# A change to a kernel

A Trainium2 kernel in raw Bass. Each change is traced through the code before it is run; then its result is given, and at the end why.

## The inputs

The reference program's inputs, by name, type and shape:

~~~text
x: float32 [4, 1024, 512]
ctx_1024: float32 [4, 64, 512]
fside_Bx16xSxS2_0: float32 [4, 16, 1024, 64]
L0_xattn_wq: float32 [512, 1024]
L0_xattn_bq: float32 [1024]
L0_xattn_wk: float32 [512, 1024]
L0_xattn_bk: float32 [1024]
L0_xattn_wv: float32 [512, 1024]
L0_xattn_bv: float32 [1024]
L0_xattn_wo: float32 [1024, 512]
L0_xattn_bo: float32 [512]
L0_xattn_ln_g: float32 [512]
L0_xattn_ln_b: float32 [512]
L1_xattn_ln1_g: float32 [512]
L1_xattn_ln1_b: float32 [512]
L1_xattn_ln2_g: float32 [512]
L1_xattn_ln2_b: float32 [512]
L1_xattn_ln3_g: float32 [512]
L1_xattn_ln3_b: float32 [512]
L1_xattn_a1_wq: float32 [512, 512]
L1_xattn_a1_wk: float32 [512, 512]
L1_xattn_a1_wv: float32 [512, 512]
L1_xattn_a1_wo: float32 [512, 512]
L1_xattn_a1_bo: float32 [512]
L1_xattn_a2_wq: float32 [512, 512]
L1_xattn_a2_wk: float32 [512, 512]
L1_xattn_a2_wv: float32 [512, 512]
L1_xattn_a2_wo: float32 [512, 512]
L1_xattn_a2_bo: float32 [512]
L1_xattn_ff_w1: float32 [512, 4096]
L1_xattn_ff_b1: float32 [4096]
L1_xattn_ff_w2: float32 [2048, 512]
L1_xattn_ff_b2: float32 [512]
L1_xattn_d_q1: float32 [1]
L1_xattn_d_k1: float32 [1]
L1_xattn_d_v1: float32 [1]
L1_xattn_d_w1: float32 [1]
L1_xattn_d_q2: float32 [1]
L1_xattn_d_k2: float32 [1]
L1_xattn_d_v2: float32 [1]
L1_xattn_d_w2: float32 [1]
~~~

## The kernel

This version passes the check below. Parts that the changes do not touch are left out, as marked.

~~~python
from contextlib import ExitStack
import concourse.bass as bass
from concourse import mybir
F32 = mybir.dt.float32
F32R = mybir.dt.float32r
BF16 = mybir.dt.bfloat16
FP16 = mybir.dt.float16
ALU = mybir.AluOpType
ACT = mybir.ActivationFunctionType
AX = mybir.AxisListType.X
P = 128
B, S, D = 4, 1024, 512
# ... lines 13 to 15 left out
CH = 512
NC = S // CH
NT = CH // P
KT = D // P
# ... lines 20 to 22 left out
FT = FF // P
# ... lines 24 to 96 left out
    return key[1] in MIXED or key in FIRST
def block_order():
# ... lines 99 to 102 left out
        for i, key in enumerate(first):
            slot[key] = (1, 0, 2)[i % 3]
        for key in later:
            slot[key] = 1 if key[1] == "q2" else 0
        order += first + later
    landed, count = {}, [0] * 3
    for key in order:
        count[slot[key]] += 16 if split_on_chip(key) else 32
        landed[key] = count[slot[key]]
    return order, slot, landed
# ... lines 113 to 124 left out
def bank_fills():
# ... lines 126 to 132 left out
    for b in range(B):
        for n in range(NC * b, NC * b + NC):
# ... lines 135 to 138 left out
            fills += [("h1T", n, k, k) for k in range(KT)]
            fills += [("q1", n, m, (4, 5, 0, 1)[m]) for m in range(HG)]
            fills += [("k1", n, m, 2 + m) for m in range(HG)]
            fills += [("v1", n, t, t) for t in range(NT)]
        for n in range(NC * b, NC * b + NC):
            fills += [("s1", n, u, 2 * ((u + n) % 2)) for u in range(UNITS)]
            fills += [("p1T", n, u, 4) for u in range(UNITS)]
            fills += [("a1", n, hg, 5) for hg in range(HG)]
            fills += [("o1", n, t, t % 2) for t in range(NT)]
            fills += [("h2T", n, k, 2 + k) for k in range(KT)]
            fills += [("q2", n, m, m) for m in range(HG)]
            for t in range(NT):
                fills += [("s2", n, t, (4, 2)[t % 2]), ("p2T", n, t, 0), ("a2", n, t, 1)]
            fills += [("o2", n, t, (4, 5, 2, 3)[t]) for t in range(NT)]
            fills += [("h3T", n, k, ((0, 1, 4, 5), (4, 5, 0, 1))[n % NC][k]) for k in range(KT)]
    for n in range(CHUNKS):
        fills += [("f", n, k, 6 + k % 2) for k in range(NF)]
    place, count = {}, [0] * 8
    for *key, bank in fills:
        place[tuple(key)] = (bank, count[bank])
        count[bank] += 1
    return place
FILL = bank_fills()
ORDER = {key: n for n, key in enumerate(FILL)}
EARLY_CONSTS = ("L0_xattn_bk", "L0_xattn_bq", "L0_xattn_bv")
N_CONST = 6 + 7 + 8
SPLITS = ["k0a", "k0b", "v0a", "v0b", "o0a", "o0b", "k2", "v2"]
RAWS = ["k0a", "k0b", "q0a", "q0b", "v0a", "v0b", "o0a", "o0b", "k2", "v2"]
N_RAW = 3
SPLIT_END = {"k0a": ("k0", 1), "k0b": ("k0", 3), "v0a": ("v0", 1), "v0b": ("v0", 3), "o0a": ("N", 3, 1, 1),
             "o0b": ("N", 7, 1, 1), "k2": ("k2", 1), "v2": ("v2", 1)}
# ... lines 170 to 175 stand in the diff
        self.sem = sem
        self.value = {key: by * (n + 1) for n, key in enumerate(keys)}
    def at(self, key):
        return self.value[key]
def build(nc, a, out):
    ctx = ExitStack()
    with ctx:
        def sb(name, shape, dt=F32):
            return ctx.enter_context(nc.sbuf_tensor(name, shape, dt))
        def sem(name):
            return ctx.enter_context(nc.semaphore(name))
        def signal(name, keys, by=1):
            return Signal(sem(name), keys, by)
        def scope(items):
            with ExitStack() as s:
                return [s.enter_context(nc.sbuf_tensor(n, sh, dt)) for n, sh, dt in items]
        def dram(name, shape, dt=F32):
            return nc.dram_tensor(name, shape, dt, kind="Internal").ap()
        kept = dram("kept", (6, 2, P, 2048))
        mixed = dram("mixed", (16, P, 2048))
        pieces = dram("pieces", (PIECES, 2, P, 1024))
        crows = dram("crows", (B, P, H * SC))
        k2s = dram("k2s", (P, HG, B * SC), BF16)
        v2s = dram("v2s", (B * SC, D), BF16)
        rows = {n: sb(f"row_{n}", [P, a[n].shape[0]]) for n in
                ("L0_xattn_bo", "L0_xattn_ln_g", "L0_xattn_ln_b", "L1_xattn_a1_bo", "L1_xattn_a2_bo", "L1_xattn_ff_b2")}
        cols = {n: sb(f"col_{n}", [P, a[n].shape[0] // P]) for n in
                ("L0_xattn_bq", "L0_xattn_bk", "L0_xattn_bv", "L1_xattn_ln1_g", "L1_xattn_ln1_b", "L1_xattn_ln2_g",
                 "L1_xattn_ln2_b", "L1_xattn_ln3_g", "L1_xattn_ln3_b", "L1_xattn_ff_b1")}
        deltas = ("L1_xattn_d_q1", "L1_xattn_d_k1", "L1_xattn_d_v1", "L1_xattn_d_w1",
                  "L1_xattn_d_q2", "L1_xattn_d_k2", "L1_xattn_d_v2", "L1_xattn_d_w2")
        delta = sb("delta", [P, 8])
        inv = sb("inv", [P, 8])
        scale = sb("scale", [P, 2])
# ... lines 210 to 231 left out
        (bq_hi, bq_lo, raw0, raw1, raw2, ps_hi0, ps_hi1, ps_lo0, ps_lo1, ctx_sb, ctxT_hi, ctxT_lo, k0_hi, k0_lo, v0_hi, v0_lo,
         wq_hi, wq_lo, st0, st1, st2, st3, crow_all) = scope(
            [(f"bq_{part}", [P, PAIRS, P], F32R) for part in ("hi", "lo")] + [(f"raw{i}", [P, 4, 512], F32) for i in range(N_RAW)]
            + [(f"ps_hi{i}", [P, 4, 512], F32R) for i in range(2)] + [(f"ps_lo{i}", [P, 4, 512], F32R) for i in range(2)]
            + [("ctx_sb", [P, 2, D], F32), ("ctxT_hi", [P, KT, B * SC], F32R), ("ctxT_lo", [P, KT, B * SC], F32R)]
            + [(f"{n}0_{part}", [P, PAIRS, B * SC], F32R) for n in "kv" for part in ("hi", "lo")]
            + [(f"wq_{part}", [P, PAIRS, D], F32R) for part in ("hi", "lo")]
# ... lines 239 to 247 left out
        ht_hi = sb("ht_hi", [P, KT, CH], F32R)
        ht_lo = sb("ht_lo", [P, KT, CH], F32R)
        h3_hi = sb("h3_hi", [P, KT, CH], F32R)
        h3_lo = sb("h3_lo", [P, KT, CH], F32R)
# ... lines 252 to 286 left out
        psum = ctx.enter_context(nc.psum_tensor("psum", [P, 8, 512], F32))
# ... lines 288 to 311 left out
        prep_kept = sem("prep_kept")
        raw_piece_loaded = [signal(f"raw_piece_loaded{i}", [v for v in range(PIECES) if PIECE_SLOT[0, v] == i], 16)
                            for i in range(F_RING)]
        piece_hi_done = signal("piece_hi_done", range(PIECES))
        piece_lo_done = signal("piece_lo_done", range(PIECES))
        piece_kept = [signal(f"piece_kept{i}", [v for v in range(PIECES) if PIECE_SLOT[0, v] == i], 32) for i in range(F_RING)]
        x_loaded = [signal(f"x_loaded{i}", [n for n in chunks if n % 3 == i], 16) for i in range(3)]
        out_stored = [signal(f"out_stored{i}", [n for n in chunks if n % 3 == i], 16) for i in range(3)]
        w_loaded = [sem(f"w_loaded{i}") for i in range(3)]
        f_loaded = [sem(f"f_loaded{i}") for i in range(F_RING + 1)]
        fbias_loaded = [sem(f"fbias_loaded{i}") for i in range(3)]
        batch_loaded = signal("batch_loaded", range(B), 7 * 16)
        q1_turned_loaded = signal("q1_turned_loaded", range(CHUNKS), 32)
        p0_used = signal("p0_used", [(n, i) for n in chunks for i in range(NT)])
        w1T_used = signal("w1T_used", [(n, g) for n in chunks for g in range(UNITS // 4) if g % 4 < 3])
        xhi_done = signal("xhi_done", [(n, k) for n in chunks for k in range(KT)])
        fbias_ready = signal("fbias_ready", [(n, i) for n in chunks for i in range(STEPS0)])
        s0_ready = signal("s0_ready", [(n, i) for n in chunks for i in range(STEPS0)])
        e0_done = signal("e0_done", [(n, i) for n in chunks for i in range(STEPS0)])
        sum0_ready = signal("sum0_ready", [(n, i) for n in chunks for i in range(STEPS0)])
        p0_ready = signal("p0_ready", [(n, i) for n in chunks for i in range(STEPS0)])
        phi_done = signal("phi_done", [(n, i) for n in chunks for i in range(STEPS0)])
        batches = [range(NC * b, NC * b + NC) for b in range(B)]
        norms = [(j, n, t) for ns in batches for order in (NORM_ORDER, [(j, t) for j in (2, 3) for t in range(NT)])
                 for n in ns for j, t in order]
        var_ready = signal("var_ready", norms)
        rstd_ready = signal("rstd_ready", norms)
        z_keys = [(j, n, t) for ns in batches for part in ((1,), (2, 3)) for n in ns for j in part for t in range(NT)]
        z_ready = signal("z_ready", z_keys)
        bias_added = signal("bias_added", [key for ns in batches for part in (("bo",), ("a1_bo", "a2_bo", "ff_b2"))
                                           for n in ns for key in [(row, n) for row in part]])
        hi_done = signal("hi_done", [key for ns in batches for keys in (
            [[("h1T", n, k) for k in range(KT)] for n in ns],
            [[("a1", n, hg) for hg in range(HG)] + [("h2T", n, k) for k in range(KT)]
             + [("a2", n, t) for t in range(NT)] + [("h3T", n, k) for k in range(KT)] for n in ns]) for ks in keys for key in ks])
        rounded = signal("rounded", [key for ns in batches for keys in (
            [[(kind, n, m) for kind in ("q1", "k1", "v1") for m in range(4)] for n in ns],
            [[("q2", n, m) for m in range(4)] for n in ns]) for ks in keys for key in ks])
        units = [(n, u) for n in chunks for u in range(UNITS)]
        exp1_done = signal("exp1_done", units)
        den_ready = signal("den_ready", [(n, g) for n in chunks for g in range(UNITS // 2)])
        rec_ready = signal("rec_ready", [(n, g) for n in chunks for g in range(UNITS // 2)])
        w1_ready = signal("w1_ready", units)
        e2_done = signal("e2_done", [(n, t) for n in chunks for t in range(NT)])
        sum2_ready = signal("sum2_ready", [(n, t) for n in chunks for t in range(NT)])
        scaled2 = signal("scaled2", [(n, t) for n in chunks for t in range(NT)])
        w2_ready = signal("w2_ready", [(n, t) for n in chunks for t in range(NT)])
        up_steps = [(n, j, i) for n in chunks for j in range(4) for i in range(4)]
        gelu_done = signal("gelu_done", [(n, j) for n in chunks for j in range(4)])
        u_hi_done = signal("u_hi_done", up_steps)
        u_lo_done = signal("u_lo_done", up_steps)
        step = sem("step")
        def bank_of(key):
            return FILL[key][0]
        def bank(i):
            return psum[:, i, :]
        def wait_filled(eng, key):
            i, n = FILL[key]
            eng.wait_ge(filled[i], n + 1)
        def wait_emptied(eng, key):
            i, n = FILL[key]
            eng.wait_ge(emptied[i], n + 1)
        def wait_block(eng, key):
            eng.wait_ge(w_loaded[SLOT[key]], LANDED[key])
        def wait_block_used(eng, key):
            n, name = key
            if name == "N0":
                eng.wait_ge(p0_used.sem, p0_used.at((n, NT - 1)))
            else:
# ... lines 381 to 422 left out
        def _(sp):
# ... lines 424 to 450 left out
            for n in EARLY_CONSTS:
                sp.dma_start(cols[n][:], a[n].rearrange("(m p) -> p m", p=P), allow_slow_non_contiguous=True
# ... lines 453 to 459 left out
            for n, t in cols.items():
# ... lines 461 to 699 left out
        def _(pool):
# ... lines 701 to 711 left out
            def prep_low_part(name, k):
                if k == 0:
                    pool.wait_ge(prep_hi_done.sem, prep_hi_done.at(name))
                ins = pool.tensor_tensor(prep_lo[:, k, :], prep_raw[:, k, :], prep_hi[:, k, :].bitcast(F32), ALU.subtract)
# ... lines 716 to 730 left out
            def add_bias(n, bias):
                xc = x[:, n % 3 * NT:n % 3 * NT + NT, :]
                row = rows[bias][:].rearrange("p (o d) -> p o d", o=1).broadcast_to((P, NT, D))
                pool.tensor_tensor(xc, xc, row, ALU.add).then_inc(bias_added.sem, 1)
            def add_bias_half(n, bias, half):
                xc = x[:, n % 3 * NT + 2 * half:n % 3 * NT + 2 * half + 2, :]
                row = rows[bias][:].rearrange("p (o d) -> p o d", o=1).broadcast_to((P, 2, D))
                ins = pool.tensor_tensor(xc, xc, row, ALU.add)
                if half == 1:
                    ins.then_inc(bias_added.sem, 1)
            def add_crow(n, i):
# ... lines 742 to 745 left out
                pool.tensor_tensor(f, f, crow[:, 512 * half:512 * half + 512], ALU.add).then_inc(fbias_ready.sem, 1)
            def cross(n):
# ... lines 748 to 757 left out
                for i in range(STEPS0 + 2):
                    m = i - 2
                    if m >= 0:
# ... lines 761 to 764 left out
                        pool.tensor_tensor(e, e, r, ALU.mult).then_inc(p0_ready.sem, 1)
# ... lines 766 to 799 left out
            def scale_unit(n, u):
                if u % 2 == 0:
                    at = slice(u % 8, u % 8 + 2)
                    pool.wait_ge(exp1_done.sem, exp1_done.at((n, u + 1)))
                    pool.tensor_scalar(den1[:, at], sum1[:, at], delta[:, 3:4], None, ALU.mult).then_inc(den_ready.sem, 1)
# ... lines 805 to 810 left out
                pool.tensor_scalar(w1b[u % NH][:], e1[u % NE][:], rec1[:, u % 8:u % 8 + 1], HALF,
                                   ALU.mult, ALU.add).then_inc(w1_ready.sem, 1)
# ... lines 813 to 839 left out
            def middle(n):
# ... lines 841 to 853 left out
                for s in range(2 * NT + 1):
                    host(2 * NT + 2 + s)
                    t = s - 1
                    if 0 <= t < NT:
# ... lines 858 to 861 left out
                        pool.tensor_tensor(e, e, r, ALU.mult).then_inc(scaled2.sem, 1)
# ... lines 863 to 866 left out
                        pool.tensor_scalar(w2b[t % 2][:], e.rearrange("p h s -> p (h s)"), 1.0, HALF, ALU.mult, ALU.add
# ... lines 868 to 889 left out
        def _(act):
# ... lines 891 to 896 left out
            def shift_pairs(kind, q, hi, bias, factor):
                key = (kind, q)
                wait_filled(act, key)
                for m in (2 * q, 2 * q + 1):
                    part = bank(bank_of(key))[:, 256 * (m % 2):256 * (m % 2) + 256]
                    act.activation(hi[:, m, :], part, ACT.Identity, bias=bias[:, m:m + 1], scale=factor)
                    ins = act.activation(part, part, ACT.Identity, bias=bias[:, m:m + 1], scale=factor)
# ... lines 904 to 921 left out
            def round_up(key, buf, inv_delta, before):
# ... lines 923 to 926 left out
                act.activation(buf, bank(i), ACT.Identity, bias=rounder[:], scale=inv_delta).then_inc(emptied[i], 1)
# ... lines 928 to 941 left out
            for i in range(8):
                key = ("crow", i // 2, i % 2)
                wait_filled(act, key)
                act.activation(of_head(crow_all[:], i // 2, i % 2), by_batch(bank(bank_of(key))), ACT.Copy, scale=0.5
# ... lines 946 to 948 left out
            for q in range(4):
                shift_pairs("v0", q, v0_hi, cols["L0_xattn_bv"], 1.0)
            split_high("o0a")
            split_high("o0b")
            for j in range(KT):
                copy_rows_M(1, j)
            for m in range(4):
                copy_rows_N(m)
            split_high("k2")
            for m in range(4, PAIRS):
                copy_rows_N(m)
            split_high("v2")
            act.wait_ge(consts_ready, 1)
            for i in range(2):
                round_up(("k2", i), pq[i], inv[:, 5:6], None)
            for i in range(2):
                round_up(("v2", i), pq[i], inv[:, 6:7], (kv2_rounded.sem, kv2_rounded.at(("k2", i))))
            def prep_high(name):
                p = PREP.index(name)
                act.wait_ge(prep_loaded.sem, prep_loaded.at(name))
                if p > 0:
                    wait_prep_kept(act, PREP[p - 1])
                act.activation(prep_hi[:], prep_raw[:], ACT.Copy).then_inc(prep_hi_done.sem, 1)
            def affine(key, hi, view=lambda v: v, **kw):
                i = bank_of(key)
                wait_filled(act, key)
                act.activation(hi, view(bank(i)), ACT.Identity, **kw)
                act.activation(bank(i), bank(i), ACT.Identity, **kw).then_inc(hi_done.sem, 1)
            def block_high(key, first=0, last=3):
                s = SLOT[key]
                if first == 0:
                    wait_block(act, key)
                act.activation(w_hi[s][:, first:last + 1, :], w_mixed[s][:, first:last + 1, :], ACT.Copy
# ... lines 982 to 988 stand in the diff
                round_up(key, qt[r % 2][:], inv_delta, (rounded.sem, r - 1) if r >= 2 else None)
            def piece_high(v):
                r = PIECE_SLOT[0, v]
                act.wait_ge(raw_piece_loaded[r].sem, raw_piece_loaded[r].at(v))
                act.activation(fw_hi[r][:], unsplit[r][:], ACT.Copy).then_inc(piece_hi_done.sem, 1)
            def feed(n, plan, i):
                if n == 0:
                    for v in pieces_due(plan, LAG_HIGH, i):
                        piece_high(v)
                for k in steps_due(plan, LAG_HIGH, i):
                    kind, j, m = F_STEPS[k]
                    if kind == "a":
                        if m == 0 and (j > 0 or n > 0):
                            wait_filled(act, ("f", n if j else n - 1, F_AT["d", j - 1 if j else 3, 3]))
                        wait_emptied(act, ("f", n, k))
                        act.activation(u_hi[:, m, :], gate[:, m, :], ACT.Copy).then_inc(u_hi_done.sem, 1)
                for k in steps_due(plan, 1, i):
                    kind, j, m = F_STEPS[k]
                    if kind == "g":
                        key = ("f", n, k)
                        wait_filled(act, key)
                        if j > 0 or n > 0:
                            act.wait_ge(u_lo_done.sem, u_lo_done.at((n, j - 1, m) if j else (n - 1, 3, m)))
                        act.activation(gate[:, m, :], bank(bank_of(key)), ACT.Identity,
                                       bias=cols["L1_xattn_ff_b1"][:, FT + 4 * j + m:FT + 4 * j + m + 1]
                                       ).then_inc(emptied[bank_of(key)], 1)
                        if m == 3:
                            wait_emptied(act, ("f", n, k - 1))
                            wait_emptied(act, key)
                            act.activation(gate[:], gate[:], ACT.Gelu).then_inc(gelu_done.sem, 1)
            def cross(n):
# ... lines 1020 to 1023 left out
                for k in range(KT):
                    wait_filled(act, ("xT", n, k))
                    act.activation(ht_hi[:, k, :], bank(bank_of(("xT", n, k))), ACT.Copy).then_inc(xhi_done.sem, 1)
# ... lines 1027 to 1051 left out
                for s in range(A_TAIL - 1, A_TAIL + NT):
                    host(s)
                norm_T("h1T", n, "L1_xattn_ln1_g", "L1_xattn_ln1_b", ht_hi)
                host(A_TAIL + NT)
                host(A_TAIL + NT + 1)
                for i, kind in enumerate(("q1", "k1", "v1")):
                    for m in range(4):
                        quantise((kind, n, m), inv[:, i:i + 1])
                        if kind == "v1" and n % NC < NC - 1:
                            block_high((n + 1, "M0"), m, m)
            def self_attention(n):
                for s in range(S_SLOTS):
                    if s < UNITS:
                        wait_emptied(act, ("s1", n, s))
                        act.activation(e1[s % NE][:], e1[s % NE][:], ACT.Exp, bias=nb1[:, s % NE:s % NE + 1], scale=-1.0,
                                       accum_out=sum1[:, s % 8:s % 8 + 1]).then_inc(exp1_done.sem, 1)
                    if n == 0 and s == PREP_SLOTS[0] - 2:
                        prep_high("o2")
                    hg, at = divmod(s - LAG_T - 18, 16)
                    if hg >= 0 and at == 0:
                        weighted_high(n, hg)
                    if n >= 1:
                        feed(n - 1, host_plan(n - 1), first_in_S(n) + s)
                weighted_high(n, HG - 1)
            def weighted_high(n, hg):
                affine(("a1", n, hg), ht_hi[:, hg, :], scale=unit_v[:, 0:1])
            def middle(n):
                def host(s):
                    if n >= 1:
                        feed(n - 1, host_plan(n - 1), first_in_M(n) + s)
                for s in range(NT + 2):
                    host(s)
# ... lines 1084 to 1093 stand in the diff
                    if s < NT:
                        wait_emptied(act, ("s2", n, s))
                        act.activation(e2[s][:], e2[s][:], ACT.Exp, scale=scale[:, 1:2]).then_inc(e2_done.sem, 1)
                    t = s - 4
                    if t >= 0:
                        affine(("a2", n, t), ht_hi[:, :, t * P:t * P + P], lambda v: v.rearrange("p (m q) -> p m q", q=P),
                               scale=unit_v[:, 1:2])
                for s in range(3 * NT + 6, M_SLOTS + 2):
                    host(s)
                if n % NC == NC - 1 and n + 1 < CHUNKS:
                    block_high((n + 1, "M0"))
                if n >= 1:
                    wait_filled(act, ("f", n - 1, F_AT["a", 3, 3]))
                norm_T("h3T", n, "L1_xattn_ln3_g", "L1_xattn_ln3_b", h3_hi)
            for b in range(B):
                for n in range(NC * b, NC * b + NC):
                    cross(n)
                for n in range(NC * b, NC * b + NC):
                    self_attention(n)
                    middle(n)
            for k in range(NF + 2):
                feed(CHUNKS - 1, ALONE, k)
        @block.vector
        def _(dve):
            steps = [0]
            def link(ins):
                steps[0] += 1
                ins.then_inc(step, 1)
                return ins
            def landed():
                dve.wait_ge(step, steps[0])
            def restart():
                landed()
# ... lines 1127 to 1132 left out
            dve.tensor_scalar(bk8[:], cols["L0_xattn_bk"][:], DK0 ** -0.5, None, ALU.mult).then_inc(bk_ready, 1)
            dve.wait_ge(ident_ready, 3)
            dve.tensor_copy(ident16[:], ident[:])
            def emptied_bank(ins, key):
                return ins.then_inc(emptied[bank_of(key)], 1)
            def lo_part(lo, v, hi):
                return dve.tensor_tensor(lo, v, hi.bitcast(F32), ALU.subtract)
            bq = cols["L0_xattn_bq"][:].rearrange("p (m o) -> p m o", o=1).broadcast_to((P, PAIRS, P))
            link(dve.tensor_copy(bq_hi[:], bq))
            landed()
            lo_part(bq_lo[:], bq, bq_hi[:]).then_inc(bq_ready, 1)
            def low_pairs(kind, q, hi, lo):
# ... lines 1145 to 1147 left out
                emptied_bank(lo_part(lo[:, pair, :], bank(bank_of(key)).rearrange("p (m t) -> p m t", m=2), hi[:, pair, :]), key)
            def copy_rows_M(half, j):
# ... lines 1150 to 1152 left out
                for q in range(2):
                    key = ("M", half, j, q, 1)
                    wait_filled(dve, key)
                    emptied_bank(dve.tensor_copy(of_head(st[g % STAGED][:], q, 1), by_batch(bank(bank_of(key)))), key)
            def copy_rows_N(m):
                g = GROUPS.index(("N", m))
                wait_group_stored(dve, g - STAGED)
                for pair in range(2):
                    key = ("N", m, pair, 1)
                    wait_filled(dve, key)
                    emptied_bank(dve.tensor_copy(st[g % STAGED][:, 2 + pair, :], bank(bank_of(key))), key)
            def take_rounded(key, buf, dst):
                wait_emptied(dve, key)
                link(dve.tensor_scalar(dst, buf, -ROUND, Q_HIGH, ALU.add, ALU.min))
                landed()
                return dve.tensor_scalar(dst, dst, Q_LOW, None, ALU.max)
            for i in range(2):
# ... lines 1170 to 1172 left out
                emptied_bank(lo_part(ctxT_lo[:, ks, :], bank(bank_of(key)).rearrange("p (k t) -> p k t", k=2), ctxT_hi[:, ks, :]), key)
            for q in range(4):
                low_pairs("k0", q, k0_hi, k0_lo)
            for m in range(PAIRS):
                dve.wait_ge(wq_hi_done.sem, wq_hi_done.at(m))
                emptied_bank(lo_part(wq_lo[:, m, :], bank(bank_of(("wqT", m))), wq_hi[:, m, :]), ("wqT", m))
# ... lines 1179 to 1186 left out
            for i in range(2):
                dq, dk, dv, dw = (delta[:, 4 * i + j:4 * i + j + 1] for j in range(4))
                link(dve.scalar_tensor_tensor(scale[:, i:i + 1], dq, DH ** -0.5, dk, ALU.mult, ALU.mult))
                dve.tensor_tensor(unit_v[:, i:i + 1], dw, dv, ALU.mult)
            landed()
            dve.tensor_scalar(nscale[:], scale[:], -1.0, None, ALU.mult).then_inc(consts_ready, 1)
# ... lines 1193 to 1205 left out
            def quantise_turned(key, dst):
                r = rounds[0]
                rounds[0] += 1
                buf = qt[r % 2]
                wait_emptied(dve, key)
                link(dve.tensor_scalar(buf[:], buf[:], -ROUND, Q_HIGH, ALU.add, ALU.min))
                landed()
                link(dve.tensor_scalar(dst[0:64], buf[64:128, :], Q_LOW, None, ALU.max))
                landed()
                dve.tensor_scalar(dst[64:128], buf[0:64, :], Q_LOW, None, ALU.max).then_inc(rounded.sem, 1)
            def residual(key, xt):
                wait_filled(dve, key)
                return emptied_bank(dve.tensor_tensor(xt, bank(bank_of(key)), xt, ALU.add), key)
            def variance(j, n, t, eps):
                link(dve.bn_stats(stats[:, t, :], xs(n, t)))
                landed()
                link(dve.bn_aggr(mv[:, t, :], stats[:, t, :]))
                landed()
                dve.tensor_scalar(ve[:, t:t + 1], mv[:, t, 1:2], eps, None, ALU.add).then_inc(var_ready.sem, 1)
            def residual_variance(kind, j, n, t, eps):
                residual((kind, n, t), xs(n, t))
                wait_emptied(dve, (kind, n, t))
                variance(j, n, t, eps)
            def normalise(j, n, t):
                dve.wait_ge(rstd_ready.sem, rstd_ready.at((j, n, t)))
                dve.tensor_scalar(z[:, t, :], xs(n, t), mv[:, t, 0:1], rstd[:, t:t + 1],
                                  ALU.subtract, ALU.mult).then_inc(z_ready.sem, 1)
            def outer_norm(n, t):
                xt = xs(n, t)
                dve.wait_ge(rstd_ready.sem, rstd_ready.at((0, n, t)))
                link(dve.scalar_tensor_tensor(xt, xt, mv[:, t, 0:1], rows["L0_xattn_ln_g"][:], ALU.subtract, ALU.mult))
                landed()
# ... lines 1238 to 1248 stand in the diff
                    key = ("f", n, k)
                    if kind == "a":
                        dve.wait_ge(gelu_done.sem, gelu_done.at((n, j)))
                        wait_filled(dve, key)
                        emptied_bank(dve.scalar_tensor_tensor(gate[:, m, :], bank(bank_of(key)),
                                                              cols["L1_xattn_ff_b1"][:, 4 * j + m:4 * j + m + 1],
                                                              gate[:, m, :], ALU.add, ALU.mult), key)
                    if kind == "d":
                        if j == 0 and m == 0:
                            dve.wait_ge(bias_added.sem, bias_added.at(("ff_b2", n)))
                        residual(key, xs(n, m))
            def cross(n):
                def host(s):
                    if n >= NC:
                        feed(NC * (n // NC) - 1, FROM_A, A_SLOTS * (n % NC) + s)
                host(0)
                for k in range(KT):
                    key = ("xT", n, k)
                    dve.wait_ge(xhi_done.sem, xhi_done.at((n, k)))
                    emptied_bank(lo_part(ht_lo[:, k, :], bank(bank_of(key)), ht_hi[:, k, :]), key)
                for i in range(STEPS0 + 2):
                    if i < STEPS0:
                        number = n * STEPS0 + i
                        key = ("s0", n, i)
                        e = e0[i % 4][:]
                        dve.wait_ge(fbias_ready.sem, fbias_ready.at((n, i)))
                        wait_filled(dve, key)
                        emptied_bank(dve.scalar_tensor_tensor(e.rearrange("p h s -> p (h s)"),
                                                              fbias[number % 3][:].rearrange("p h s -> p (h s)"), 2.0,
                                                              bank(0), ALU.mult, ALU.add), key)
                        wait_emptied(dve, key)
                        link(dve.tensor_reduce(mx[i % 2][:, 0:8], e, AX, ALU.max))
                        landed()
                        top = mx[i % 2][:, 0:8].rearrange("p (g o) -> p g o", o=1).broadcast_to((P, 8, SC))
                        dve.tensor_tensor(e, e, top, ALU.subtract).then_inc(s0_ready.sem, 1)
                    m = i - 1
                    if 0 <= m < STEPS0:
                        dve.wait_ge(e0_done.sem, e0_done.at((n, m)))
                        if m >= 2:
                            dve.wait_ge(p0_ready.sem, p0_ready.at((n, m - 2)))
                        link(dve.tensor_reduce(rs[m % 2][:, 0:8], e0[m % 4][:], AX, ALU.add))
                        landed()
                        dve.reciprocal(rr[m % 2][:, 0:8], rs[m % 2][:, 0:8]).then_inc(sum0_ready.sem, 1)
                    m = i - 2
                    if m >= 0:
                        dve.wait_ge(phi_done.sem, phi_done.at((n, m)))
                        emptied_bank(lo_part(p0_lo[m % 2][:], bank(1), p0_hi[m % 2][:]), ("p0T", n, m))
                    if i == STEPS0:
                        dve.wait_ge(bias_added.sem, bias_added.at(("bo", n)))
                        residual_variance("o0", 0, n, 0, EPS0)
                    if i == STEPS0 + 1:
                        residual_variance("o0", 0, n, 1, EPS0)
                        outer_norm(n, 0)
                    host(1 + i)
                host(A_TAIL - 1)
                for t in range(NT):
                    host(A_TAIL + t)
                    if t + 2 < NT:
                        residual_variance("o0", 0, n, t + 2, EPS0)
# ... lines 1308 to 1314 stand in the diff
                    wait_filled(dve, ("f", NC * (n // NC) - 1, PIECE_END[6]))
                for m in range(HG):
                    quantise(("q1", n, m), q1[n % NC][:, m, :])
                for m in range(HG):
                    if n % NC == 0:
                        quantise(("k1", n, m), k1[n % NC][:, m, :])
                    else:
                        quantise_turned(("k1", n, m), k1[n % NC][:, m, :])
                for t in range(NT):
                    quantise(("v1", n, t), v1[:, n % NC * NT + t, :])
            def weighted_low(n, hg):
                key = ("a1", n, hg)
                dve.wait_ge(hi_done.sem, hi_done.at(key))
                emptied_bank(lo_part(ht_lo[:, hg, :], bank(bank_of(key)), ht_hi[:, hg, :]), key)
            def self_attention(n):
                for s in range(S_SLOTS):
                    if s < UNITS:
                        wait_filled(dve, ("s1", n, s))
                        i = bank_of(("s1", n, s))
                        if s >= NE:
                            dve.wait_ge(w1_ready.sem, w1_ready.at((n, s - NE)))
                        emptied_bank(dve.tensor_scalar(e1[s % NE][:], psum[:, i:i + 2, :].rearrange("p i n -> p (i n)"),
                                                       nscale[:, 0:1], LARGEST, ALU.mult, ALU.min,
                                                       accum_out=nb1[:, s % NE:s % NE + 1]), ("s1", n, s))
                    u = s - LAG_T
                    if 0 <= u < UNITS:
                        key = ("p1T", n, u)
                        wait_filled(dve, key)
                        if u % 4 == 0 and u >= 8:
                            g = u // 4 - 2
                            if g % 4 == 3:
                                wait_filled(dve, ("a1", n, g // 4))
                            else:
                                dve.wait_ge(w1T_used.sem, w1T_used.at((n, g)))
                        emptied_bank(dve.tensor_scalar(w1T[u % 8][:].rearrange("p k q -> p (k q)"),
                                                       bank(bank_of(key)).bitcast(FP16), -HALF, W_HIGH, ALU.add, ALU.min), key)
                    hg, at = divmod(s - LAG_T - 19, 16)
                    if hg >= 0 and at == 0:
                        weighted_low(n, hg)
                    if n >= 1:
                        feed(n - 1, host_plan(n - 1), first_in_S(n) + s)
                weighted_low(n, HG - 1)
            def middle(n):
                def host(s):
                    if n >= 1:
                        feed(n - 1, host_plan(n - 1), first_in_M(n) + s)
                dve.wait_ge(bias_added.sem, bias_added.at(("a1_bo", n)))
                for s in range(NT + 2):
                    host(s)
                    if s < NT:
# ... lines 1365 to 1374 stand in the diff
                    if s < NT:
                        key = ("s2", n, s)
                        i = bank_of(key)
                        wait_filled(dve, key)
                        sc = psum[:, i:i + 2, :].rearrange("p i (h s) -> p (i h) s", s=SC)
                        link(dve.tensor_reduce(mx[s % 2][:], sc, AX, ALU.max))
                        landed()
                        top = mx[s % 2][:].rearrange("p (h o) -> p h o", o=1).broadcast_to((P, H, SC))
                        emptied_bank(dve.tensor_tensor(e2[s][:], sc, top, ALU.subtract), key)
                    t = s - 1
                    if 0 <= t < NT:
                        dve.wait_ge(e2_done.sem, e2_done.at((n, t)))
                        link(dve.tensor_reduce(rs[t][:], e2[t][:], AX, ALU.add))
                        landed()
                        link(dve.tensor_scalar(rs[t][:], rs[t][:], delta[:, 7:8], None, ALU.mult))
                        landed()
                        dve.reciprocal(rr[t][:], rs[t][:]).then_inc(sum2_ready.sem, 1)
                    t = s - 3
                    if 0 <= t < NT:
                        key = ("p2T", n, t)
                        wait_filled(dve, key)
                        emptied_bank(dve.tensor_scalar(w2T[t % 2][:].rearrange("p k q -> p (k q)"),
                                                       bank(bank_of(key)).bitcast(FP16), -HALF, W_HIGH, ALU.add, ALU.min), key)
                    t = s - 4
                    if 0 <= t < NT:
                        key = ("a2", n, t)
                        q = slice(t * P, t * P + P)
                        dve.wait_ge(hi_done.sem, hi_done.at(key))
                        emptied_bank(lo_part(ht_lo[:, :, q], bank(bank_of(key)).rearrange("p (m q) -> p m q", q=P), ht_hi[:, :, q]), key)
                    t = s - 5
                    if 0 <= t < NT:
                        if t == 0:
                            dve.wait_ge(bias_added.sem, bias_added.at(("a2_bo", n)))
                        residual_variance("o2", 3, n, t, EPS1)
                        if t >= 1:
                            normalise(3, n, t - 1)
# ... lines 1411 to 1417 stand in the diff
                for n in range(NC * b, NC * b + NC):
                    self_attention(n)
                    middle(n)
                restart()
            for k in range(NF + 2):
                feed(CHUNKS - 1, ALONE, k)
        @block.tensor
        def _(pe):
            pe.wait_ge(ident_ready, 3)
            def wait_empty(key):
                i, n = FILL[key]
                if n > 0:
                    pe.wait_ge(emptied[i], n)
            def wait_bank(i, key):
                n = sum(1 for k in FILL if FILL[k][0] == i and ORDER[k] < ORDER[key])
                pe.wait_ge(emptied[i], n)
            def done(ins, key):
                return ins.then_inc(filled[bank_of(key)], 1)
            def three(o, s_hi, s_lo, m_hi, m_lo, first, last):
                pe.matmul(o, s_hi, m_hi, start=first, stop=False)
                pe.matmul(o, s_hi, m_lo, start=False, stop=False)
                return pe.matmul(o, s_lo, m_hi, start=False, stop=last)
            def nothing(k):
                pass
            def context_features(key, name, m, columns):
                i = SPLITS.index(name) % 2
                cs = slice(m % 4 * P, m % 4 * P + P)
                o = bank(bank_of(key))[:, columns]
                for k in range(KT):
                    ins = three(o, ps_hi[i][:, k, cs], ps_lo[i][:, k, cs], ctxT_hi[:, k, :], ctxT_lo[:, k, :], k == 0, k == KT - 1)
                return ins
# ... lines 1449 to 1541 left out
            def feature_major(key, block_key, m, wait=nothing):
                s = SLOT[block_key]
                cs = slice(m * P, m * P + P)
                for k in range(KT):
                    wait(k)
                    ins = three(bank(bank_of(key)), w_hi[s][:, k, cs], w_lo[s][:, k, cs], ht_hi[:, k, :], ht_lo[:, k, :],
                                k == 0, k == KT - 1)
                return ins
            def token_major(o, block_key, t, hi, lo, first=True, last=True, wait=nothing):
                s = SLOT[block_key]
                q = slice(t * P, t * P + P)
                for k in range(KT):
                    wait(k)
                    ins = three(o, hi(k, q), lo(k, q), w_hi[s][:, k, :], w_lo[s][:, k, :], first and k == 0, last and k == KT - 1)
                return ins
            def of_ht_hi(k, q):
                return ht_hi[:, k, q]
            def of_ht_lo(k, q):
                return ht_lo[:, k, q]
            def norm_T(kind, j, n, t):
                pe.wait_ge(z_ready.sem, z_ready.at((j, n, t)))
                for k in range(KT):
                    key = (kind, n, k)
                    if t == 0:
                        wait_empty(key)
                    ins = pe.transpose(bank(bank_of(key))[:, t * P:t * P + P], z[:, t, k * P:k * P + P], ident[:])
                    if t == NT - 1:
                        done(ins, key)
# ... lines 1570 to 1578 left out
            def feed(n, plan, i):
                for quarter in range(plan.ends[i - 1] if i else 0, plan.ends[i]):
# ... lines 1581 to 1597 left out
                    else:
# ... lines 1599 to 1601 left out
                        if step_k == 0:
                            wait_emptied(pe, ("h3T", n, k))
# ... lines 1604 to 1606 left out
                        ins = three(o, w[0], w[1], h3_hi[:, k, :], h3_lo[:, k, :], k == 0, k == KT - 1)
# ... lines 1608 to 1614 left out
            def cross(n):
# ... lines 1616 to 1657 left out
                for t in range(NT):
                    host(A_TAIL + t)
                    norm_T("h1T", 1, n, t)
                for i, kind in enumerate(("q1", "k1")):
                    wait_projection(n, kind)
                    for m in range(HG):
                        key = (kind, n, m)
                        wait_empty(key)
                        done(feature_major(key, (n, kind), m, when_split("h1T", n, i == 0 and m == 0)), key)
# ... lines 1667 to 1717 left out
            def middle(n):
# ... lines 1719 to 1723 left out
                for t in range(NT + 2):
# ... lines 1725 to 1732 left out
                    if t >= 2:
                        norm_T("h2T", 2, n, t - 2)
                for m in range(HG):
# ... lines 1736 to 1740 left out
                    done(feature_major(key, (n, "q2"), m, when_split("h2T", n, m == 0)), key)
# ... lines 1742 to 1783 left out
                for t in range(NT):
                    host(4 * NT + 3 + t)
                    norm_T("h3T", 3, n, t)
# ... lines 1787 to 1794 left out
NAMES = ["x", "ctx_1024", "fside_Bx16xSxS2_0", "L0_xattn_wq", "L0_xattn_bq", "L0_xattn_wk", "L0_xattn_bk", "L0_xattn_wv",
         "L0_xattn_bv", "L0_xattn_wo", "L0_xattn_bo", "L0_xattn_ln_g", "L0_xattn_ln_b", "L1_xattn_ln1_g",
         "L1_xattn_ln1_b", "L1_xattn_ln2_g", "L1_xattn_ln2_b", "L1_xattn_ln3_g", "L1_xattn_ln3_b", "L1_xattn_a1_wq",
# ... lines 1798 to 1815 left out
~~~

## The check

Each version is built for the chip and then run in the instruction-level simulator with its race detector on. The run must end, and the outputs must be finite and agree with the reference within bounds. A version can fail by a data race, a semaphore race, a deadlock, NaN or inf, wrong values, a read of memory that it has not written, or a refusal by the build. The simulator fills memory that was never written with NaN and refuses most reads of bytes that still belong to an earlier tile.

## Change 1, to the kernel above

~~~diff
--- before.py
+++ after.py
@@ -170,6 +170,7 @@
 GROUPS = [("M", half, j) for half in range(2) for j in range(KT)] + [("N", m) for m in range(PAIRS)]
 GROUP_DMAS = {"M": 1, "N": 4}
 STAGED = 4
+WRITTEN_BACK = 2
 NORM_ORDER = [(0, 0), (0, 1), (1, 0), (0, 2), (1, 1), (0, 3), (1, 2), (1, 3)]
 class Signal:
     def __init__(self, sem, keys, by=1):
@@ -982,7 +983,13 @@
                                ).then_inc(block_hi_done.sem, last + 1 - first)
             def norm_T(kind, n, g, bias, hi):
                 for k in range(KT):
-                    affine((kind, n, k), hi[:, k, :], scale=cols[g][:, k:k + 1], bias=cols[bias][:, k:k + 1])
+                    key = (kind, n, k)
+                    to_column = {"scale": cols[g][:, k:k + 1], "bias": cols[bias][:, k:k + 1]}
+                    if k < WRITTEN_BACK:
+                        affine(key, hi[:, k, :], **to_column)
+                    else:
+                        wait_filled(act, key)
+                        act.activation(hi[:, k, :], bank(bank_of(key)), ACT.Identity, **to_column).then_inc(hi_done.sem, 1)
             def quantise(key, inv_delta):
                 r = rounds[0]
                 rounds[0] += 1
@@ -1084,10 +1091,9 @@
                     if n == 0 and s == NT + 1:
                         for v in range(F_RING):
                             piece_high(v)
+                norm_T("h2T", n, "L1_xattn_ln2_g", "L1_xattn_ln2_b", ht_hi)
                 for m in range(HG):
                     host(NT + 2 + m)
-                    if m == 0:
-                        norm_T("h2T", n, "L1_xattn_ln2_g", "L1_xattn_ln2_b", ht_hi)
                     quantise(("q2", n, m), inv[:, 4:5])
                 for s in range(NT + 4):
                     host(2 * NT + 2 + s)
@@ -1238,11 +1244,19 @@
                 link(dve.scalar_tensor_tensor(xt, xt, rstd[:, t:t + 1], rows["L0_xattn_ln_b"][:], ALU.mult, ALU.add))
                 landed()
                 variance(1, n, t, EPS1)
-            def low_T(kind, n, hi, lo):
+            def low_T(kind, n, g, bias, hi, lo):
+                for k in range(WRITTEN_BACK, KT):
+                    key = (kind, n, k)
+                    wait_filled(dve, key)
+                    link(dve.tensor_scalar(z[:, k, :], bank(bank_of(key)), cols[g][:, k:k + 1], cols[bias][:, k:k + 1],
+                                           ALU.mult, ALU.add))
                 for k in range(KT):
                     key = (kind, n, k)
                     dve.wait_ge(hi_done.sem, hi_done.at(key))
-                    emptied_bank(lo_part(lo[:, k, :], bank(bank_of(key)), hi[:, k, :]), key)
+                    if k == WRITTEN_BACK:
+                        landed()
+                    whole = bank(bank_of(key)) if k < WRITTEN_BACK else z[:, k, :]
+                    emptied_bank(lo_part(lo[:, k, :], whole, hi[:, k, :]), key)
             def feed(n, plan, i):
                 for k in steps_due(plan, 1, i):
                     kind, j, m = F_STEPS[k]
@@ -1308,7 +1322,7 @@
                     normalise(1, n, t)
                     if t + 1 < NT:
                         outer_norm(n, t + 1)
-                low_T("h1T", n, ht_hi, ht_lo)
+                low_T("h1T", n, "L1_xattn_ln1_g", "L1_xattn_ln1_b", ht_hi, ht_lo)
                 host(A_TAIL + NT)
                 host(A_TAIL + NT + 1)
                 if n % NC == NC - 1 and n > NC:
@@ -1365,10 +1379,9 @@
                         residual_variance("o1", 2, n, s, EPS1)
                     if 1 <= s <= NT:
                         normalise(2, n, s - 1)
+                low_T("h2T", n, "L1_xattn_ln2_g", "L1_xattn_ln2_b", ht_hi, ht_lo)
                 for m in range(HG):
                     host(NT + 2 + m)
-                    if m == 0:
-                        low_T("h2T", n, ht_hi, ht_lo)
                     quantise(("q2", n, m), q2T[:, m, :])
                 for s in range(2 * NT + 1):
                     host(2 * NT + 2 + s)
@@ -1411,7 +1424,7 @@
                 normalise(3, n, NT - 1)
                 for s in range(4 * NT + 3, M_SLOTS + 2):
                     host(s)
-                low_T("h3T", n, h3_hi, h3_lo)
+                low_T("h3T", n, "L1_xattn_ln3_g", "L1_xattn_ln3_b", h3_hi, h3_lo)
             for b in range(B):
                 for n in range(NC * b, NC * b + NC):
                     cross(n)
~~~

### Trace

1. The hunks, in the diff's order.
 - `WRITTEN_BACK = 2` is new.
 - ACT `norm_T`: k = 0, 1 still go through `affine`. k = 2, 3 do one `activation` from the bank to `hi` and increment `hi_done`, with no write back to PSUM.
 - ACT `middle`: `norm_T("h2T")` moves ahead of `host(NT + 2)`.
 - DVE `low_T` gains `g` and `bias`. For k = 2, 3 it reads the bank into `z[:, k, :]`, and the later subtraction reads `z`.
 - DVE `cross`, `middle` and the h3T call pass the new arguments, and the h2T call moves ahead of `host(NT + 2)`.

2. Semaphore counts. `hi_done` has one key per (kind, n, k). Old `affine` increments once, on its second activation; the new branch increments once, on its only one. Order on ACT stays k = 0, 1, 2, 3. `emptied[bank]` still gets one increment per key from `emptied_bank(lo_part(...))`. `FILL` is unchanged. `step` gains two `link` calls, and `landed()` waits for the current `steps[0]`. The counts agree.

3. Does the overwrite of `z` destroy something PE has yet to transpose? PE runs t = 0..3, and for each t transposes `z[:, t, k*P:...]` for k = 0..3. `done` for k = 2 comes at (t=3, k=2), after every t = 2 transpose, so `z[:, 2, :]` is no longer needed. The one transpose left, (t=3, k=3), reads `z[:, 3, :]`. DVE writes that slab only after `wait_filled` of k = 3, which that transpose raises. The Trainium skill states that matmuls complete in program order, and a transpose is a matmul. Closed by `wait_filled(dve, key)`.

4. Is `z` landed before it is subtracted? Both `tensor_scalar` calls are linked, and at `k == WRITTEN_BACK` comes `landed()`, before the first read of `z[:, 2, :]`. It covers both linked writes, so k = 3 is safe too. The next writer of `z` is a `normalise` on DVE. Before the next normalise, linked steps pass through `landed()` (for instance in `variance`), and the engine is a strict queue, so the old reads are over.

5. Shapes and operands. D = CH = 512 and NT = KT = 4, so `z[:, k, :]` is [128, 512], matching `bank(i)` and `hi[:, k, :]`. The `tensor_scalar` has one PSUM tensor input, an SBUF output and two [P, 1] scalars, both from `cols`, which are F32. The declaration of `z` is left out; it is transposed with `ident[:]` into an F32 bank. No refusal appears.

6. Who writes `cols["L1_xattn_ln*"]` before DVE reads them? SP's loop over `cols.items()` does. `N_CONST = 6 + 7 + 8` counts the rows, the seven later columns and the deltas together. DVE reads `delta` just below lines left out, where that wait would stand, and already reads `cols["L1_xattn_ff_b1"]` in `feed`. The exact wait is not printed, but nothing printed contradicts it.

7. Values. ACT rounds `scale*x + bias` once; DVE may round twice. `hi` comes from ACT and `lo = whole - hi` from DVE, so `hi + lo` equals DVE's fp32 value up to the rounding of `lo`. The difference is one fp32 rounding. No wrong value follows.

8. Moved h2T calls: can they deadlock? ACT needs `filled` of h2T, which PE raises in its slot t = NT + 1 = 5. DVE needs `hi_done`, which ACT raises without its `host(6)`. PE reaches slot 5 only if its feed in slots 0..5 needs no bank 6 or 7 emptied by ACT or DVE in host(6). Bank use is `6 + k % 2`, so step k needs step k-2 emptied. ACT and DVE take a step at lag 1, so one finished by slot 4 is emptied by host(5). A cycle through these banks needs one PE slot that touches three steps; `plan.ends` counts quarters of steps and its numbers are left out. The printed lines give no cycle.

9. Reuse of the bank after h2T. k = 2 is bank 4 and k = 3 is bank 5. The next PE fill waits for `emptied`, raised by the `lo_part` of that key. That instruction stands behind the DVE read of the bank and behind `hi_done` of the same key, so ACT's read has ended too. No overwrite of a bank still being read.

10. What orders ACT's and DVE's reads of one bank? ACT for k = 2 does `wait_filled(act, key)` and then `act.activation(hi[:, k, :], bank(bank_of(key)), ...)`. DVE for k = 2 does `wait_filled(dve, key)` and then `dve.tensor_scalar(z[:, k, :], bank(bank_of(key)), ...)`. Both wait only for `filled[bank] >= n + 1`. DVE waits for `hi_done` only in its second loop, after the read. ACT waits for nothing from DVE. All 128 partitions of one bank are read by two engines with no edge between them: bank 2 or 3 for h1T, 4 or 5 for h2T, and 4 or 5 (n even) or 0 or 1 (n odd) for h3T.

11. Does it matter when both only read? The Trainium skill's PSUM page says that any two different engines on one bank and 32-partition quadrant at once raise `PSUM_COLLISION`, a ScalarE read with a VectorE read included, and that the readers mostly get wrong data. Before the change each bank was read by ACT, rewritten by ACT, and read by DVE only after `hi_done`, so this pair was always ordered.

12. Do they overlap in time? In h1T, ACT does four activations of 512 columns on k = 0, 1 before touching bank 2, roughly 4 × 0.6 µs. DVE starts with bank 2 and then bank 3, under 0.7 µs each, so it tends to be gone first. That is a timing margin and no semaphore. In h3T, DVE has `host(s)` for s from 19 to `M_SLOTS + 1` between the last `normalise` and `low_T`; ACT has its own hosts and, for n >= 1, a wait on ("f", n-1, ...). Either engine can be the late one, so the two reads can meet. A check that goes by ordering meets the pair first at ("h1T", 0, 2).

13. Weighing. Counts, `z` reuse, operands and values close. The cycle in step 8 is possible only with unseen plan numbers. The fault that stands on printed lines is the unordered pair of ACT and DVE reads of one PSUM bank for k = 2, 3, present in every norm. Should read against read go unreported when the two miss each other in time, the version would run with right values. The forecast is a PSUM bank conflict, reported as a data race, first at h1T of chunk 0.

Verdict before the run: it fails with a data race (chance of passing: 36 in 100).

### Result

The version failed with a data race.

~~~text
PsumBankConflict: PSUM bank conflict (core 0): Activation READ(psum) and the earlier DVE READ(psum) both use PSUM bank 2, partitions 0-31, and nothing orders them: the earlier instruction is DVE instruction #164 and engine Activation is only synchronized with DVE instructions through #163.
Prior Instruction I-9318 : DVE TensorScalarPtr wait:S[filled2]>=15 out=[dt.float32@z_set+1024:[[2048, 128], [1, 512]]] in=[dt.float32@psum_set+1024:[[4096, 128], [1, 512]], dt.float32@col_L1_xattn_ln1_g_set+2:[[4, 128], [1, 1]], dt.float32@col_L1_xattn_ln1_b_set+2:[[4, 128], [1, 1]]] op0=AluOpType.mult reverse0=False op1=AluOpType.add reverse1=False apply_transpose=False is_tensor_scalar_addr=False is_scalar_tensor_tensor=False is_tensor_tensor_scan=False negate_second_output=False  update:S[step]++1
Current Instruction I-5859 : ACT Activation wait:S[filled2]>=15 out=[dt.float32r@ht_hi_set+1024:[[2048, 128], [1, 512]]] in=[dt.float32@psum_set+1024:[[4096, 128], [1, 512]], dt.float32@col_L1_xattn_ln1_b_set+2:[[4, 128], [1, 1]], dt.float32@col_L1_xattn_ln1_g_set+2:[[4, 128], [1, 1]], 0] func=ActivationFunctionType.Identity  update:S[hi_done]++1
~~~

## Trying a fix

Step 10 found this. DVE #164 is the `tensor_scalar` of h1T, k = 2 into `z`; it and the Activation read of bank 2 both wait only for `filled2` >= 15. The repair must put one read behind the other; Activation already signals `hi_done`, and `low_T` serves all three norms.

~~~diff
--- before.py
+++ after.py
@@ -1248,5 +1248,5 @@
                 for k in range(WRITTEN_BACK, KT):
                     key = (kind, n, k)
-                    wait_filled(dve, key)
+                    dve.wait_ge(hi_done.sem, hi_done.at(key))
                     link(dve.tensor_scalar(z[:, k, :], bank(bank_of(key)), cols[g][:, k:k + 1], cols[bias][:, k:k + 1],
                                            ALU.mult, ALU.add))
~~~

The DVE read of each unwritten bank now follows the Activation read, and `hi_done` also carries the filled wait, so `z` stays safe from the transposes. No count changes. DVE already waited for all four `hi_done` values in this function, and Activation needs nothing from DVE between them, so no new cycle appears. What remains is a fault in later chunks, such as the moved h2T calls against left-out plan numbers. A pass is likely. Chance of passing: 85 in 100.

The patched version failed with a data race.

~~~text
RaceCondition: Single-core race (core 0)
WRITE(e1_1) without proper synchronization with prior op READ(z) which is DVE instruction #538, but this WRITE is only synchronized with DVE instructions through #537.
Prior Instruction I-10160 : DVE TensorTensor wait:S[step]>=148 out=[dt.float32r@h3_lo_set+1024:[[2048, 128], [1, 512]]] in=[dt.float32@z_set+1024:[[2048, 128], [1, 512]], dt.float32@h3_hi_set+1024:[[2048, 128], [1, 512]]] op=AluOpType.subtract  update:S[emptied4]++1
[cut]
~~~

### A second try, on top of the first

The bank conflict is gone; another fault that it hid now shows. DVE #538 is the subtraction of h3T, k = 2, in chunk 0, reading `z[:, 2, :]` and raising `emptied4`. The message is cut, so the writer is likely DVE's `e1[1]` step of chunk 1, on bytes shared with `z`. Unit 1 there fills banks 0 and 1, behind h3T's k = 0 and 1, which gives exactly #537. Nothing before it waits for banks 4 and 5. The change set this off by making the subtractions read `z`, without `link` or a later wait. For h1T and h2T, `quantise` likely supplies the order. The repair must make DVE wait until the last subtraction has finished. The end of `low_T` is the place, since it covers all three norms and both bank orders.

~~~diff
--- before.py
+++ after.py
@@ -1258,4 +1258,5 @@
                     whole = bank(bank_of(key)) if k < WRITTEN_BACK else z[:, k, :]
                     emptied_bank(lo_part(lo[:, k, :], whole, hi[:, k, :]), key)
+                wait_emptied(dve, (kind, n, KT - 1))
             def feed(n, plan, i):
                 for k in steps_due(plan, 1, i):
~~~

The last subtraction stands behind the one of k = 2 in DVE's queue, so its `emptied` count covers both reads of `z` before any `e1` write. DVE waits only for its own issued instruction, so no cycle arises, and no count changes; the next increment of that bank follows a fill that waited for this one. Another engine or a DMA writing bytes shared with `z` in a later batch remains possible, since the placement is left out. A pass is likelier. Chance of passing: 80 in 100.

The patched version passed the check.

The run confirms that each reported pair is ordered and no further fault follows in the simulator; the patched version was not run on a chip. Both patches cure, with more order than needed: DVE's subtraction for k = 0 now follows Activation on k = 3, giving up that overlap. The closing wait also covers h1T and h2T; that `quantise` already orders them rests partly on left-out lines.

## Why change 1 failed

The Trainium skill's PSUM page gives the first rule: two engines on one bank and quadrant must be ordered, reads included. Before the change, DVE read the bank for every k only after `hi_done`, which ACT raised once its own accesses were over.

The second rule is that an engine instruction's write to bytes that two tensors share must follow the completion of an earlier read through the other tensor, also where both stand on one engine's queue; the code builds such order, for instance, with `link` and `landed()` or a wait on the reader's own count. The message shows that `e1_1` and `z` share bytes. Before the change the subtraction read PSUM, so it left no read of `z` open across the norm's end. The new subtraction raises only `emptied`, and its completion has to be known before those bytes are written again.

A chip is exposed to the first fault too: overlapping ScalarE and VectorE reads raised `PSUM_COLLISION` in measurement and mostly returned wrong data. Whether these two overlap in a given execution is timing, not run. Whether a chip would meet the second fault was not run either; the message is cut before its writer, and that the writer is a DVE instruction is inferred.

The trace in hindsight. Step 10 decided the first fault by setting both `wait_filled` lines side by side, and step 11 supplied the rule that two reads also conflict. The doubt in step 13, that read against read might go unreported, is settled: it is reported.

The second fault lies where step 4 closed `z`. It looked only at the next `normalise`, without the left-out declaration, and so missed that `e1` buffers can be the next thing written on those bytes. Its ground, the linked steps that pass through `landed()`, holds for that `normalise` and not for a write that comes before them: a place in the queue alone does not show that an earlier read has completed. Step 13 repeated the error when it counted `z` reuse as closed. A list of everything placed on the bytes of `z` would have found it.

Step 6 rested on a left-out wait for the constants, step 8 on the numbers of `plan.ends`, and step 12 on estimated times. The patched version keeps the moved h2T calls and passes, so step 8's suspected cycle does not exist in the simulator's run. It also keeps the two-rounding value of step 7 within the bounds.

To carry over. When a change removes a PSUM write-back so that a second engine reads the bank itself, check that one engine's read waits for the other's; a shared wait on the producer orders neither read against the other. When it stages the value in another buffer, check also the next write of every tensor that shares that buffer's bytes.
